# A change to a kernel

A Trainium2 kernel in raw Bass. Each change is traced through the code before it is run; then its result is given, and at the end why.

## The inputs

From the reference program:

~~~python
kernel_name = 'mk_gnn_resnorm_d1_gnn_r64_60270e'
_drawn_inputs = setup_inputs
def setup_inputs(seed: int=0):
    np.random.seed(seed)
    _w = jnp.asarray
    def _rec_inputs():
        import jax
        import jax.numpy as jnp
        _gk = jax.random.key(seed)
        x = -0.000202 + 1 * jax.random.normal(jax.random.fold_in(_gk, 1), (50000, 128), jnp.float32)
        src = jax.random.randint(jax.random.fold_in(_gk, 2), (12500,), 0, 50000, jnp.int32)
        dst = jnp.minimum((50000 * jax.random.uniform(jax.random.fold_in(_gk, 3), (12500,)) ** 2.0).astype(jnp.int32), 49999)
        _o = jnp.argsort(dst, stable=True)
        src = src[_o]
        dst = dst[_o]
        edge_attr_128 = -5.16925e-05 + 1.00005 * jax.random.normal(jax.random.fold_in(_gk, 11), (12500, 128), jnp.float32)
        return (x, src, dst, edge_attr_128)
    x, src, dst, edge_attr_128 = _rec_inputs()
    def _L0_gnn_setup():
        import jax, jax.numpy as jnp
        import numpy as np
        N_NODES = 50000
        N_EDGES = 12500
        X_DIM = 128
        HID = 128
        IN_CH = X_DIM + HID
        OUT_CH = 128
        key = jax.random.key(seed)
        ks = jax.random.split(key, 10)
        x = jax.random.normal(ks[0], (N_NODES, X_DIM), dtype=jnp.float32)
        edge_index = jax.random.randint(ks[1], (2, N_EDGES), 0, N_NODES, dtype=jnp.int64)
        edge_attr = jax.random.normal(ks[2], (N_EDGES, HID), dtype=jnp.float32)
        def lin(k, fan_in, fan_out):
            k1, k2 = jax.random.split(k)
            bound = 1.0 / np.sqrt(fan_in)
            W = jax.random.uniform(k1, (fan_in, fan_out), minval=-bound, maxval=bound, dtype=jnp.float32)
            b = jax.random.uniform(k2, (fan_out,), minval=-bound, maxval=bound, dtype=jnp.float32)
            return (W, b)
        W0, b0 = lin(ks[3], IN_CH, HID)
        W2, b2 = lin(ks[4], HID, HID)
        W3, b3 = lin(ks[5], HID, OUT_CH)
        return {'x': x, 'edge_index': edge_index, 'edge_attr': edge_attr, 'W0': W0, 'b0': b0, 'W2': W2, 'b2': b2, 'W3': W3, 'b3': b3}
    _L0_gnn_all = _L0_gnn_setup()
    _L0_gnn_in = {k: v for k, v in _L0_gnn_all.items() if k in ('W0', 'b0', 'W2', 'b2', 'W3', 'b3')}
    del _L0_gnn_all
    return {'x': x, 'src': src, 'dst': dst, 'edge_attr_128': edge_attr_128, 'L0_gnn_W0': _L0_gnn_in['W0'], 'L0_gnn_b0': _L0_gnn_in['b0'], 'L0_gnn_W2': _L0_gnn_in['W2'], 'L0_gnn_b2': _L0_gnn_in['b2'], 'L0_gnn_W3': _L0_gnn_in['W3'], 'L0_gnn_b3': _L0_gnn_in['b3']}
def setup_inputs(seed=0):
    import zlib
    import numpy as np
    out = dict(_drawn_inputs(seed))
    spreads = {}
    factors = {'L0_gnn_b0': 5.114}
    for name, (base, spread) in spreads.items():
        noise = np.random.default_rng([zlib.crc32(name.encode()), seed]).standard_normal(out[name].shape)
        drawn = base * np.exp(spread * noise) if base else spread * noise
        out[name] = jnp.asarray(drawn.astype(out[name].dtype))
    for name, factor in factors.items():
        out[name] = (out[name] * factor).astype(out[name].dtype)
    return out
~~~

## The kernel

This version passes the check below. Parts that the changes do not touch are left out, as marked.

~~~python
from contextlib import ExitStack
import concourse.bass as bass
from concourse import mybir
ALU = mybir.AluOpType
ACT = mybir.ActivationFunctionType
AX_X = mybir.AxisListType.X
F32 = mybir.dt.float32
BF16 = mybir.dt.bfloat16
I32 = mybir.dt.int32
P = 128
J = 4
EPS = 1e-5
# ... lines 13 to 17 left out
PAD = 2.0 ** 127
def gnn_resnorm(nc, x, src, attr, W0, b0, W2, b2, W3, b3, x_items, pairs, word_rows, key_rows, out):
    N, F = x.shape
    E = src.shape[0]
    EP = 125
    EC = E // EP
    assert F == P and E == EP * EC and EC % J == 0 and EC <= P
    assert N <= KEY_MASK and N < SKIP and E <= 2 ** ID_BITS and E < P * P
    ROWS = J * P
    COLS = J * EP
    ND = -(-N // ROWS)
    NE = EC // J
    WORD_ROWS = -(-E // P)
    ROW_BITS = 9
    assert ROWS == 1 << ROW_BITS
# ... lines 33 to 38 stand in the diff
        ITEMS.append(("edge", g))
        if g < NE - 1:
            ITEMS += [("dense", len(ITEMS) - g - 1 + n) for n in range(DENSE_BETWEEN)]
    LAST = len(ITEMS)
    ITEMS.append(("last", 0))
    NI = len(ITEMS)
    DENSE_AT = [c for c in range(NI) if ITEMS[c][0] == "dense"]
    EDGE_AT = [c for c in range(NI) if ITEMS[c][0] == "edge"]
    assert [ITEMS[c][1] for c in DENSE_AT] == list(range(ND)) and [ITEMS[c][1] for c in EDGE_AT] == list(range(NE))
    LOG = 7
    def distances(k, low, high):
        return [1 << b for b in reversed(range(k)) if low <= b < high]
    first = sum(([("flip", k - 1, 0)] * (k > 1) + [("compare", k, d) for d in distances(k, 0, LOG)]
                 for k in range(1, LOG + 1)), [])
    GROUPS = [first[n:n + 7] for n in range(0, len(first), 7)]
    TURNED_FROM = len(GROUPS)
# ... lines 55 to 60 left out
    NET_AT = [1]
    for group in GROUPS:
        NET_AT.append((NET_AT[-1] + len(group)) % 2)
    SORT_AT = 1
    KEY_AT = SORT_AT + len(GROUPS)
    PAIR_X = {2 + 3 * g // 2: g for g in range(NE)}
    PAIR_ATTR = {2 + g: g for g in range(NE)}
    SUM_LEAD = 1
    SUMS = {EDGE_AT[g] - SUM_LEAD: g for g in range(NE)}
    END_AT = max(SUMS) + 2
    STEPS_END = NI + 5
    FUSED_FROM = 3
    assert max(PAIR_X) + 4 < min(SUMS) and KEY_AT + 5 < min(SUMS) and END_AT <= LAST
    with ExitStack() as ctx:
        def sb(name, shape, dt=F32):
            return ctx.enter_context(nc.sbuf_tensor(name, shape, dt))
        def psum(name):
# ... lines 78 to 88 stand in the diff
        w3 = sb("w3", [P, P])
        w3c = sb("w3c", [P, P])
        b_in = sb("b_in", [P, 3])
        w3_sum = sb("w3_sum", [P, 1])
        w3_mean = sb("w3_mean", [P, 1])
        minus_one = sb("minus_one", [P, 1])
        bias_x = sb("bias_x", [P, 1])
        bias1 = sb("bias1", [P, 1])
        neg_bias1 = sb("neg_bias1", [P, 1])
        bias2 = sb("bias2", [P, 1])
        neg_bias2 = sb("neg_bias2", [P, 1])
        bias_rest = sb("bias_rest", [P, 2])
        bias_low = sb("bias_low", [P, 2], BF16)
        bias_parts = sb("bias_parts", [P, 2, 3])
        bias_rows = sb("bias_rows", [P, 2, P], BF16)
        ones_row = sb("ones_row", [P, J * P], BF16)
        eps = sb("eps", [P, 1])
        diff_i = sb("diff_i", [P, P], I32)
        diff = sb("diff", [P, P])
        prow_i = sb("prow_i", [P, 1], I32)
        prow_f = sb("prow_f", [P, 1])
        ident = sb("ident", [P, P])
        center = sb("center", [P, P])
        zeros = sb("zeros", [P, P])
        next_row = sb("next_row", [P, P])
        first_row = sb("first_row", [P, P])
        last_row = sb("last_row", [P, P])
        word_i = sb("word_i", [P, P], I32)
        edge_id = sb("edge_id", [P, EC], I32)
        word_half = sb("word_half", [P, P], I32)
        word_gray = sb("word_gray", [P, P], I32)
        flips = sb("flips", [P, LOG + 2, P], I32)
        src_i = sb("src_i", [P, EC], I32)
        src_high = sb("src_high", [P, EC], I32)
        net = sb("net", [P, 2, P])
        words = sb("words", [P, EP])
        keyA_i = sb("keyA_i", [P, EP], I32)
        keyA = sb("keyA", [P, EP])
        key_i = sb("key_i", [P, EC], I32)
        key = sb("key", [P, EC])
        edge_i = sb("edge_i", [P, EC], I32)
        dup = sb("dup", [P, 3, EP])
        target = sb("target", [P, EP])
        target_i = sb("target_i", [P, EC], I32)
        end_next = sb("end_next", [P, 1])
        end_before = sb("end_before", [P, 1])
        end_dup = sb("end_dup", [P, 1])
        end_target = sb("end_target", [P, 1])
        end_i = sb("end_i", [P, 2], I32)
        firsts = sb("firsts", [P, EC])
        ends = sb("ends", [P, EC])
        goes_on = sb("goes_on", [P, EC])
        stops = sb("stops", [P, EC])
        end_mask = sb("end_mask", [P, EC])
        keyB = sb("keyB", [P, SLOTS, COLS])
        same = sb("same", [P, 2 * J, EP])
        x_early = sb("x_early", [P, SLOTS, J, P])
        pair_edge = sb("pair_edge", [P, EC, 2 * P])
        dense_need = sb("dense_need", [P, NE], I32)
        x_end = sb("x_end", [P, P])
        sumT = sb("sumT", [P, SUM_SLOTS, COLS])
        end_parts = sb("end_parts", [P, EC, 2])
        tails = sb("tails", [P, EC])
        lastT = sb("lastT", [P, EC])
        last_sum = sb("last_sum", [P, P])
        end_sumT = sb("end_sumT", [P, EC])
        x_sb = sb("x_sb", [P, SLOTS, J * P])
        xT = sb("xT", [P, SLOTS, J * P])
        e1 = sb("e1", [P, 2, J * P])
        e2 = sb("e2", [P, 2, J * P])
# ... lines 159 to 166 stand in the diff
        weights_loaded = sem("weights_loaded")
        src_loaded = sem("src_loaded")
        consts_made = sem("consts_made")
        dve_chain = sem("dve_chain")
        setup_mm = sem("setup_mm")
        b3_ready = sem("b3_ready")
        biases_ready = sem("biases_ready")
        net_done = sem("net_done")
        net_turned = sem("net_turned")
        keyA_ready = sem("keyA_ready")
        keys_stored = sem("keys_stored")
        key_ready = sem("key_ready")
        edge_ready = sem("edge_ready")
        words_stored = sem("words_stored")
        words_loaded = sem("words_loaded")
        words_turned = sem("words_turned")
        key_mm = sem("key_mm")
        target_known = sem("target_known")
        target_turned = sem("target_turned")
        target_ready = sem("target_ready")
        ends_ready = sem("ends_ready")
        same_ready = sem("same_ready")
        same_free = sem("same_free")
        sum_ready = sem("sum_ready")
        parts_ready = sem("parts_ready")
        last_ready = sem("last_ready")
        last_turned = sem("last_turned")
        last_sum_ready = sem("last_sum_ready")
        end_sum_mm = sem("end_sum_mm")
        end_sum_ready = sem("end_sum_ready")
        x_end_loaded = sem("x_end_loaded")
        turn_ready = sem("turn_ready")
        xT_ready = sem("xT_ready")
# ... lines 200 to 209 left out
        log_ready = sem("log_ready")
        seed_ready = sem("seed_ready")
        newton_step = sem("newton_step")
        rstd_ready = sem("rstd_ready")
        o_ready = sem("o_ready")
# ... lines 215 to 224 left out
        def at_least(eng, semaphore, value):
            if value > 0:
                eng.wait_ge(semaphore, value)
        def got(g):
            return 16 * J * (g // SLOTS + 1)
        def is_dense(c):
            return ITEMS[c][0] == "dense"
        def item_in(c):
            return 0 <= c < NI
        def blocks(c):
            return 1 if c == LAST else J
        def rows(c):
            return P if is_dense(c) else EC if c == LAST else EP
# ... lines 238 to 251 left out
        def _(sp):
# ... lines 253 to 262 left out
            def load(d):
                if d >= SLOTS:
                    sp.wait_ge(xT_ready, DENSE_AT[d - SLOTS] + 1)
                sp.dma_start(x_sb[:, d % SLOTS, :], x_items[d * P:(d + 1) * P, :]).then_inc(x_loaded[d % SLOTS], 16)
            def store(d):
                sp.wait_ge(o_ready, DENSE_AT[d] + 1)
# ... lines 269 to 280 left out
                last = min(E, ROWS * (g + 1))
                sp.dma_start(pairs[ROWS * g:last, P:2 * P], attr[ROWS * g:last, :]).then_inc(attr_paired, 16)
            def load_keys(g):
                k = g % SLOTS
                at_least(sp, same_ready, J * (g - SLOTS + 1))
                sp.dma_start(keyB[:, k, :],
                             key_rows[g * COLS:g * COLS + COLS].rearrange("(a e) -> a e", a=1).to_broadcast([P, COLS]))\
                    .then_inc(keyB_loaded[k], 16)
            for c in range(AHEAD):
                load(c)
            for c in range(STEPS_END):
                if c == KEY_AT:
                    sp.wait_ge(net_done, DONE[-1])
                    sp.dma_start(word_rows.rearrange("(c e) -> c e", e=P), net[0:WORD_ROWS, NET_AT[-1], :]).then_inc(words_stored, 16)
                    sp.wait_ge(words_stored, 16)
# ... lines 296 to 303 stand in the diff
                if c in PAIR_ATTR:
                    pair_attr(PAIR_ATTR[c])
                if c in PAIR_X:
                    pair_x(PAIR_X[c])
                if c == KEY_AT + 2:
                    sp.wait_ge(keyA_ready, 1)
                    sp.dma_start(key_rows.rearrange("(c e) -> c e", e=EP), keyA[0:EC, :]).then_inc(keys_stored, 16)
                if c == KEY_AT + 4:
                    sp.wait_ge(keys_stored, 16)
                    for g in range(SLOTS):
                        load_keys(g)
                if c in SUMS and SUMS[c] + SLOTS < NE:
                    load_keys(SUMS[c] + SLOTS)
            confirm(ND - 2)
            confirm(ND - 1)
        @block.gpsimd
        def _(pool):
# ... lines 321 to 325 left out
            def fetch_x(g):
                k = g % SLOTS
                at_least(pool, x_paired[k], 16 * (g // SLOTS))
# ... lines 329 to 333 left out
            def gather(g):
# ... lines 335 to 337 left out
                for c in range(J * g, J * g + J):
                    nc.gpsimd.indirect_dma_start(
                        out=pair_edge[0:EP, c, :], out_offset=None, in_=pairs[:, :],
                        in_offset=bass.IndirectOffsetOnAxis(ap=edge_i[0:EP, c:c + 1], axis=0),
                    ).then_inc(pair_got[k], 16)
            def scatter_out(g):
                need = pool.value_load(dense_need[0:1, g:g + 1], min_val=2, max_val=ND)
                pool.wait_ge(o_ready, EDGE_AT[g] + 1)
                pool.wait_ge(dense_out, need)
                pool.sem_inc(scatter_on, 1)
                for c in range(J * g, J * g + J):
                    nc.gpsimd.indirect_dma_start(
                        out=out[:, :], out_offset=bass.IndirectOffsetOnAxis(ap=target_i[0:EP, c:c + 1], axis=0),
                        in_=pair_edge[0:EP, c, 0:P], in_offset=None, bounds_check=N - 1, oob_is_err=False,
# ... lines 352 to 361 left out
            pool.wait_ge(ends_ready, 1)
# ... lines 363 to 366 left out
            pool.wait_ge(target_ready, 1)
# ... lines 368 to 370 left out
            pool.wait_ge(o_ready, LAST + 1)
            nc.gpsimd.indirect_dma_start(
                out=out[:, :], out_offset=bass.IndirectOffsetOnAxis(ap=end_i[0:EC, 1:2], axis=0),
                in_=x_end[0:EC, :], in_offset=None, bounds_check=N - 1, oob_is_err=False,
            ).then_inc(scattered, 16)
            pool.wait_ge(scattered, 16 * (EC + 1))
        @block.tensor
        def _(pe):
            T = nc.tensor
            def small_products():
                pe.wait_ge(weights_loaded, 16 * 7)
                pe.wait_ge(b3_ready, 1)
                T.matmul(l1_ps[0][:, 0:1], w2[:], minus_one[:], start=True, stop=True)
                T.matmul(l2_ps[0][:, 0:1], center[:], b_in[:, 2:3], start=True, stop=False)
                T.matmul(l2_ps[0][:, 0:1], w3c[:], minus_one[:], start=False, stop=True).then_inc(setup_mm, 1)
                pe.wait_ge(b3_ready, 2)
                T.matmul(z_ps[0][:, 0:1], w0x[:], bias_x[:], start=True, stop=True).then_inc(setup_mm, 1)
# ... lines 388 to 412 stand in the diff
                        if half == 0:
                            pe.wait_ge(pair_got[g % SLOTS], got(g))
                            at_least(pe, sum_ready, g)
# ... lines 416 to 432 stand in the diff
            def layer1(s, c):
                n = cols(c)
                pe.wait_ge(xT_ready, c + 1)
                at_least(pe, h1_ready, c - 1)
                ps = l1_ps[c % 2][:, 0:n]
                alone = is_dense(c) and not fused(s, 1)
                mm = T.matmul(ps, w0x[:], xT[:, c % SLOTS, 0:n], start=True, stop=alone)
                if alone:
                    mm.then_inc(l1_ready, 1)
                elif is_dense(c):
                    add_bias(ps, 0, n, l1_ready)
                elif c == LAST:
                    pe.wait_ge(end_sum_ready, 1)
                    T.matmul(ps, w0e[:], end_sumT[:, :], start=False, stop=True).then_inc(l1_ready, 1)
                else:
                    g = ITEMS[c][1]
                    pe.wait_ge(sum_ready, g + 1)
                    T.matmul(ps, w0e[:], sumT[:, g % SUM_SLOTS, 0:n], start=False, stop=True).then_inc(l1_ready, 1)
            def turn(c):
                q = rows(c)
                if c == LAST:
# ... lines 454 to 465 stand in the diff
                pe.wait_ge(h1_ready, c + 1)
                at_least(pe, h2_ready, c - 1)
                mm = T.matmul(l2_ps[c % 2][:, 0:n], w2[:], h1[:, c % 2, 0:n], start=True, stop=not fused(s, 2))
                if fused(s, 2):
                    add_bias(l2_ps[c % 2][:, 0:n], 1, n, l2_ready)
                else:
                    mm.then_inc(l2_ready, 1)
# ... lines 473 to 481 stand in the diff
            small_products()
            for c in range(STEPS_END):
                if c == FUSED_FROM:
                    pe.wait_ge(biases_ready, 3)
                if c == END_AT:
                    end_sums()
                parts = []
                if item_in(c - 1):
                    parts.append(lambda: layer1(c, c - 1))
                if item_in(c) and not is_dense(c):
                    parts.append(lambda: turn(c))
                if item_in(c - 2):
                    parts.append(lambda: layer2(c, c - 2))
                if item_in(c - 3):
# ... lines 496 to 499 left out
                elif SORT_AT + TURNED_FROM <= c < KEY_AT:
                    beside = [lambda: None, lambda: turn_net(c - SORT_AT - TURNED_FROM)]
                elif c == KEY_AT + 1:
                    beside = [lambda: None, lambda: None, turn_words]
                elif c == KEY_AT + 2:
                    beside = [lambda: None, lambda: None, row_keys]
                elif c == KEY_AT + 3:
                    beside = [lambda: None, lambda: None, turn_target]
                elif c in SUMS:
                    beside = sums(SUMS[c])
                run(parts, beside)
        @block.scalar
        def _(act):
            A = nc.scalar
            def copy_sums(g):
                n = COLS
# ... lines 516 to 522 stand in the diff
                    d = ITEMS[c][1]
                    act.wait_ge(x_loaded[d % SLOTS], 16 * (d // SLOTS + 1))
# ... lines 525 to 531 stand in the diff
                n = cols(c)
                act.wait_ge(ready, c + 1)
                at_least(act, free, c - 1)
                A.activation(e[:, c % 2, 0:n], ps[:, 0:n], ACT.Exp, bias=bias[:, 0:1]).then_inc(done, 1)
            def squares(c):
# ... lines 537 to 552 stand in the diff
                parts = []
                if item_in(c - 1):
                    parts.append(lambda: exp(c - 1, l1_ps[(c - 1) % 2], l1_ready, minus_one if fused(c, 1) and is_dense(c - 1) else bias1, e1,
                                             h1_ready, exp1_ready))
                if item_in(c):
                    parts.append(lambda: turned(c))
                if item_in(c - 2):
                    parts.append(lambda: exp(c - 2, l2_ps[c % 2], l2_ready, minus_one if fused(c, 2) else bias2, e2,
                                             h2_ready, exp2_ready))
                if c in SUMS:
                    parts.append(lambda: copy_sums(SUMS[c]))
                if item_in(c - 3):
                    parts.append(lambda: squares(c - 3))
                run(parts, [])
        @block.vector
        def _(dve):
            chain = [0]
            def link(ins):
                chain[0] += 1
                ins.then_inc(dve_chain, 1)
                dve.wait_ge(dve_chain, chain[0])
            V = nc.vector
            def constants():
                V.memset(zeros[:], 0.0)
                V.memset(minus_one[:], -1.0)
                V.memset(eps[:], EPS)
                V.memset(ones_row[:], 1.0)
                V.memset(net[:, 0, :], PAD)
# ... lines 581 to 583 left out
                link(V.tensor_copy(diff[:], diff_i[:]))
                V.tensor_scalar(ident[:], diff[:], 0.0, None, ALU.is_equal)
                link(V.tensor_scalar(center[:], diff[:], 0.0, -1.0 / P, ALU.is_equal, ALU.add))
            def row_constants():
                V.tensor_scalar(next_row[:], diff[:], 1.0, None, ALU.is_equal)
                V.tensor_scalar(first_row[:], zeros[:], prow_f[:, 0:1], 0.0, ALU.add, ALU.is_equal)
                V.tensor_scalar(last_row[:], zeros[:], prow_f[:, 0:1], float(EP - 1), ALU.add, ALU.is_equal)
            def biases():
                dve.wait_ge(weights_loaded, 16 * 7)
                link(V.reduce_sum(w3_sum[:], w3[:], AX_X))
                link(V.tensor_scalar(w3_mean[:], w3_sum[:], 1.0 / P, None, ALU.mult))
                V.tensor_scalar(w3c[:], w3[:], w3_mean[:, 0:1], None, ALU.subtract).then_inc(b3_ready, 1)
                dve.wait_ge(setup_mm, 1)
                V.tensor_copy(bias_x[:], l2_ps[0][:, 0:1]).then_inc(b3_ready, 1)
                link(V.tensor_scalar(bias2[:], l1_ps[0][:, 0:1], b_in[:, 1:2], None, ALU.add))
                V.tensor_scalar(neg_bias2[:], bias2[:], -1.0, None, ALU.mult)
                dve.wait_ge(setup_mm, 2)
                link(V.tensor_tensor(bias1[:], b_in[:, 0:1], z_ps[0][:, 0:1], ALU.subtract))
                V.tensor_scalar(neg_bias1[:], bias1[:], -1.0, None, ALU.mult).then_inc(biases_ready, 1)
            def split_biases():
                V.tensor_scalar(bias_rest[:, 0:1], bias1[:], 1.0, None, ALU.add)
                link(V.tensor_scalar(bias_rest[:, 1:2], bias2[:], 1.0, None, ALU.add))
                for part in range(3):
                    link(V.tensor_copy(bias_low[:], bias_rest[:]))
                    if part < 2:
                        link(V.tensor_copy(bias_parts[:, :, part], bias_low[:]))
                        link(V.tensor_tensor(bias_rest[:], bias_rest[:], bias_parts[:, :, part], ALU.subtract))
                    else:
# ... lines 612 to 619 stand in the diff
                V.tensor_scalar(flips[:, LOG, :], word_i[:], LOG - 1, SIGN, ALU.logical_shift_right, ALU.logical_shift_left)
                V.tensor_scalar(flips[:, LOG + 1, :], word_i[:], 1, SIGN, ALU.logical_shift_right, ALU.logical_shift_left)
                V.tensor_scalar(edge_id[0:EP, :], edge_id[0:EP, :], TOP, None, ALU.bitwise_or)
                dve.wait_ge(src_loaded, 16)
                link(V.tensor_scalar(src_high[0:EP, :], src_i[0:EP, :], ID_BITS, None, ALU.logical_shift_left))
                V.tensor_tensor(word_gray[:], word_i[:], word_half[:], ALU.bitwise_xor)
                link(V.tensor_tensor(net[0:EP, 0, 0:EC].bitcast(I32), src_high[0:EP, :], edge_id[0:EP, :],
                                     ALU.bitwise_or))
                V.tensor_tensor(net[:, 1, :].bitcast(I32), net[:, 0, :].bitcast(I32), flips[:, LOG + 1, :], ALU.bitwise_xor)\
                    .then_inc(net_done, 1)
                for k in range(LOG):
                    last = V.tensor_scalar(flips[:, k, :], word_gray[:], k, SIGN, ALU.logical_shift_right, ALU.logical_shift_left)
                link(last)
            def sort_group(n):
                half = [NET_AT[n]]
                done = [DONE[n]]
                def one(m):
                    op, k, d = GROUPS[n][m]
                    to = net[:, 1 - half[0], :]
# ... lines 639 to 645 stand in the diff
                    if op == "compare":
                        a, b = (words.rearrange("p (b h d) -> p b h d", h=2, d=d)[:, :, h, :] for h in range(2))
                        low, high = (to.rearrange("p (b h d) -> p b h d", h=2, d=d)[:, :, h, :] for h in range(2))
                        V.tensor_tensor(low, a, b, ALU.min).then_inc(net_done, 1)
                        V.tensor_tensor(high, a, b, ALU.max).then_inc(net_done, 1)
                        done[0] += 2
                    elif op == "flip":
                        mask = flips[:, k if k < LOG else LOG if k == 2 * LOG - 1 else k - LOG, :]
                        V.tensor_tensor(to.bitcast(I32), words.bitcast(I32), mask, ALU.bitwise_xor).then_inc(net_done, 1)
                        done[0] += 1
                    else:
                        V.tensor_copy(to, words).then_inc(net_done, 1)
                        done[0] += 1
                    half[0] = 1 - half[0]
                def some(first, last):
                    def do():
                        for m in range(first, min(last, len(GROUPS[n]))):
                            one(m)
                    return do
# ... lines 665 to 671 stand in the diff
                V.tensor_copy(key[0:EP, :], key_i[0:EP, :]).then_inc(key_ready, 1)
                link(V.tensor_scalar(keyA_i[0:EC, :], words[0:EC, :].bitcast(I32), ID_BITS, KEY_MASK,
                                     ALU.logical_shift_right, ALU.bitwise_and))
                V.tensor_copy(keyA[0:EC, :], keyA_i[0:EC, :]).then_inc(keyA_ready, 1)
                dve.wait_ge(keyA_ready, 1)
                V.tensor_scalar(end_next[0:EC, :], keyA[0:EC, EP - 1:EP], 1.0, None, ALU.add).then_inc(keyA_ready, 1)
                V.tensor_tensor(dup[0:EC, 0, 0:EP - 1], keyA[0:EC, 0:EP - 1], keyA[0:EC, 1:EP], ALU.is_equal)
# ... lines 679 to 685 stand in the diff
                link(V.scalar_tensor_tensor(out=dup[0:EC, 2, :], in0=keyA[0:EC, :], scalar=end_before[0:EC, 0:1],
                                            in1=dup[0:EC, 1, :], op0=ALU.is_equal, op1=ALU.max))
# ... lines 688 to 695 stand in the diff
                V.tensor_tensor(stops[:, 1:EC], ends[:, 1:EC], ends[:, 0:EC - 1], ALU.not_equal)
                link(V.tensor_scalar(end_mask[0:EC, :], ends[0:EC, :], last_key, None, ALU.is_equal))
                V.tensor_copy(end_i[0:EC, 0:1], last_key)
                V.tensor_tensor(goes_on[:, 1:EC], goes_on[:, 1:EC], stops[:, 1:EC], ALU.mult)
                V.tensor_copy(end_i[0:EC, 1:2], end_target[0:EC, :])
                link(V.tensor_copy(dense_need[0:1, :], ends[0:1, J - 1:EC:J]))
                link(V.tensor_scalar(dense_need[0:1, :], dense_need[0:1, :], ROW_BITS, None, ALU.logical_shift_right))
# ... lines 703 to 709 stand in the diff
                        c = J * g + j
                        if j == 0:
                            dve.wait_ge(keyB_loaded[g % SLOTS], 16 * (g // SLOTS + 1))
                        at_least(dve, same_free, c + 1 - 2 * J)
                        V.tensor_scalar(same[0:EP, c % (2 * J), :], keyB[0:EP, g % SLOTS, EP * j:EP * j + EP],
                                        key[0:EP, c:c + 1], None, ALU.is_equal).then_inc(same_ready, 1)
                    return do
                return [one(j) for j in range(J)]
            def keep_parts(g):
                dve.wait_ge(sum_ready, g + 1)
                spans = sumT[:, g % SUM_SLOTS, :].rearrange("p (j q) -> p j q", q=EP)
                V.tensor_copy(end_parts[:, J * g:J * g + J, :], spans[:, :, 0:EP:EP - 1]).then_inc(parts_ready, 1)
            def end_sums():
                dve.wait_ge(parts_ready, NE)
                V.tensor_copy(lastT[:, EC - 1:EC], end_parts[:, EC - 1:EC, 1])
# ... lines 725 to 733 stand in the diff
                if add_first:
                    at_least(dve, used, c - 1)
                    V.scalar_tensor_tensor(out=h[:, c % 2, 0:n], in0=e[:, c % 2, 0:n], scalar=1.0, in1=ps[:, 0:n],
                                           op0=ALU.min, op1=ALU.max).then_inc(done, 1)
                    return
                mins[min_ready] = mins.get(min_ready, 0) + 1
                V.tensor_scalar(e[:, c % 2, 0:n], e[:, c % 2, 0:n], 1.0, bias[:, 0:1], ALU.min, ALU.add).then_inc(min_ready, 1)
                dve.wait_ge(min_ready, mins[min_ready])
                at_least(dve, used, c - 1)
                V.scalar_tensor_tensor(out=h[:, c % 2, 0:n], in0=ps[:, 0:n], scalar=neg_bias[:, 0:1],
                                       in1=e[:, c % 2, 0:n], op0=ALU.max, op1=ALU.add).then_inc(done, 1)
            mins = {}
# ... lines 746 to 756 stand in the diff
                V.scalar_tensor_tensor(out=rstd[0:q, c % 2, 0:b], in0=t, scalar=1.5, in1=y, op0=ALU.add, op1=ALU.mult)\
                    .then_inc(rstd_ready, 1)
            def normalise(c):
                q = rows(c)
                b = blocks(c)
                kind, n = ITEMS[c]
                dve.wait_ge(rstd_ready, c + 1)
                if kind == "dense":
                    at_least(dve, stored[n % SLOTS], 16 * (n // SLOTS))
                    rows_out = o_sb[:, n % SLOTS, :].rearrange("p (j f) -> p j f", j=J)
                elif kind == "edge":
# ... lines 768 to 774 stand in the diff
            biases()
            pack()
            split_biases()
            row_constants()
            for c in range(STEPS_END):
                if c == END_AT:
                    end_sums()
                def first_layer():
                    if item_in(c - 1):
                        elu(fused(c, 1) and is_dense(c - 1), c - 1, l1_ps[(c - 1) % 2], bias1, neg_bias1, e1, exp1_ready, min1_ready, h1,
                            l2_ready, h1_ready)
                def second_layer():
# ... lines 787 to 797 stand in the diff
                if SORT_AT <= c < KEY_AT:
                    beside = sort_group(c - SORT_AT)
                elif c == KEY_AT + 1:
                    beside = [lambda: None, lambda: None, lambda: None, sorted_keys]
                elif c == KEY_AT + 2:
                    beside = [lambda: None, lambda: None, lambda: None, targets]
                elif c == KEY_AT + 3:
                    beside = [lambda: None, lambda: None, lambda: None, keep_target]
                elif c + 1 in SUMS:
                    beside = masks(SUMS[c + 1])
                run([scale, first_layer, output, second_layer], beside)
                if c in SUMS:
                    keep_parts(SUMS[c])
_INS = ['x', 'src', 'edge_attr_128', 'L0_gnn_W0', 'L0_gnn_b0', 'L0_gnn_W2', 'L0_gnn_b2', 'L0_gnn_W3', 'L0_gnn_b3']
def kernel(**inputs):
# ... lines 813 to 824 left out
    turned = _np.concatenate([x_in[n:n + J * P].reshape(P, J, P).transpose(2, 1, 0).reshape(P, J * P) for n in starts])
    arrays["x_items_dram"] = _np.ascontiguousarray(turned)
    x_items = nc.dram_tensor("x_items_dram", turned.shape, _mybir.dt.from_np(turned.dtype), kind="ExternalInput").ap()
# ... lines 828 to 835 left out
~~~

## The check

Each version is built for the chip and then run in the instruction-level simulator with its race detector on. The run must end, and the outputs must be finite and agree with the reference within bounds. A version can fail by a data race, a semaphore race, a deadlock, NaN or inf, wrong values, a read of memory that it has not written, or a refusal by the build. The simulator fills memory that was never written with NaN and refuses most reads of bytes that still belong to an earlier tile.

## Change 1, to the kernel above

~~~diff
--- before.py
+++ after.py
@@ -33,6 +33,7 @@
     SLOTS = 4
     SUM_SLOTS = 5
     AHEAD = 3
+    Z = 3
     DENSE_BETWEEN = 2
     ITEMS = [("dense", d) for d in range(ND - DENSE_BETWEEN * (NE - 1))]
     for g in range(NE):
@@ -78,11 +79,10 @@
             return ctx.enter_context(nc.psum_tensor(name, [P, J * P], F32))
         def sem(name):
             return ctx.enter_context(nc.semaphore(name))
-        turn_ps = psum("turn_ps")
+        side_ps = psum("side_ps")
         l1_ps = [psum(f"l1_ps{k}") for k in range(2)]
         l2_ps = [psum(f"l2_ps{k}") for k in range(2)]
-        z_ps = [psum(f"z_ps{k}") for k in range(2)]
-        sum_ps = psum("sum_ps")
+        z_ps = [psum(f"z_ps{k}") for k in range(Z)]
         w0x = sb("w0x", [P, P])
         w0e = sb("w0e", [P, P])
         w2 = sb("w2", [P, P])
@@ -159,8 +159,8 @@
         h1 = sb("h1", [P, 2, J * P])
         h2 = sb("h2", [P, 2, J * P])
         sq = sb("sq", [P, J, P])
-        ssq = sb("ssq", [P, 2, J])
-        seed = sb("seed", [P, 2, J])
+        ssq = sb("ssq", [P, Z, J])
+        seed = sb("seed", [P, Z, J])
         newton = sb("newton", [P, 2, J])
         rstd = sb("rstd", [P, 2, J])
         o_sb = sb("o_sb", [P, SLOTS, J * P])
@@ -296,8 +296,8 @@
                     sp.dma_start(words[0:EC, :], word_rows[0:E].rearrange("(c e) -> c e", e=EP)).then_inc(words_loaded, 16)
                 if item_in(c) and is_dense(c) and ITEMS[c][1] + AHEAD < ND:
                     load(ITEMS[c][1] + AHEAD)
-                if item_in(c - 4) and is_dense(c - 4):
-                    d = ITEMS[c - 4][1]
+                if item_in(c - 5) and is_dense(c - 5):
+                    d = ITEMS[c - 5][1]
                     store(d)
                     if d >= 2:
                         confirm(d - 2)
@@ -388,25 +388,26 @@
             def turn_biases():
                 pe.wait_ge(biases_ready, 2)
                 for k in range(2):
-                    mm = T.transpose(sum_ps[0:3, k * P:(k + 1) * P], bias_parts[:, k, :], ident[:])
+                    mm = T.transpose(z_ps[2][0:3, k * P:(k + 1) * P], bias_parts[:, k, :], ident[:])
                 mm.then_inc(setup_mm, 1)
             def turn_net(n):
                 pe.wait_ge(net_done, DONE[TURNED_FROM + n])
-                T.transpose(turn_ps[:, (n % 2) * P:(n % 2 + 1) * P], net[:, NET_AT[TURNED_FROM + n], :], ident[:])\
+                T.transpose(side_ps[:, (n % 2) * P:(n % 2 + 1) * P], net[:, NET_AT[TURNED_FROM + n], :], ident[:])\
                     .then_inc(net_turned, 1)
             def turn_words():
                 pe.wait_ge(words_loaded, 16)
-                T.transpose(turn_ps[0:EP, P:P + EC], words[0:EC, :], ident[0:EC, 0:EC]).then_inc(words_turned, 1)
+                T.transpose(side_ps[0:EP, P:P + EC], words[0:EC, :], ident[0:EC, 0:EC]).then_inc(words_turned, 1)
             def row_keys():
                 pe.wait_ge(keyA_ready, 2)
-                T.matmul(turn_ps[0:EC, 3 * P:3 * P + 1], next_row[0:EC, 0:EC], end_next[0:EC, :], start=True, stop=True)\
+                T.matmul(side_ps[0:EC, 3 * P:3 * P + 1], next_row[0:EC, 0:EC], end_next[0:EC, :], start=True, stop=True)\
                     .then_inc(key_mm, 1)
                 pe.wait_ge(key_ready, 1)
-                T.matmul(sum_ps[:, 0:EC], first_row[0:EP, :], key[0:EP, :], start=True, stop=True)
-                T.matmul(sum_ps[:, P:P + EC], last_row[0:EP, :], key[0:EP, :], start=True, stop=True).then_inc(key_mm, 1)
+                T.matmul(side_ps[:, 0:EC], first_row[0:EP, :], key[0:EP, :], start=True, stop=True)
+                T.matmul(side_ps[:, P:P + EC], last_row[0:EP, :], key[0:EP, :], start=True, stop=True).then_inc(key_mm, 1)
             def turn_target():
                 pe.wait_ge(target_known, 1)
-                T.transpose(turn_ps[0:EP, 2 * P:2 * P + EC], target[0:EC, :], ident[0:EC, 0:EC]).then_inc(target_turned, 1)
+                pe.wait_ge(ends_ready, 1)
+                T.transpose(side_ps[0:EP, 2 * P:2 * P + EC], target[0:EC, :], ident[0:EC, 0:EC]).then_inc(target_turned, 1)
             def sums(g):
                 def some(half):
                     def do():
@@ -416,17 +417,20 @@
                         for j in range(2 * half, 2 * half + 2):
                             c = J * g + j
                             pe.wait_ge(same_ready, c + 1)
-                            T.matmul(sum_ps[:, j * EP:(j + 1) * EP], pair_edge[0:EP, c, P:2 * P], same[0:EP, c % (2 * J), :],
+                            T.matmul(side_ps[:, j * EP:(j + 1) * EP], pair_edge[0:EP, c, P:2 * P], same[0:EP, c % (2 * J), :],
                                      start=True, stop=True).then_inc(same_free, 1)
                     return do
                 if g == 0:
-                    pe.wait_ge(ends_ready, 1)
+                    pe.wait_ge(target_ready, 1)
+                else:
+                    pe.wait_ge(xT_ready, EDGE_AT[g - 1] + 1)
                 return [some(0), some(1)]
             def end_sums():
                 pe.wait_ge(last_ready, 1)
-                T.transpose(sum_ps[0:EC, 0:P], lastT[:], ident[:]).then_inc(last_turned, 1)
+                pe.wait_ge(xT_ready, EDGE_AT[-1] + 1)
+                T.transpose(side_ps[0:EC, 0:P], lastT[:], ident[:]).then_inc(last_turned, 1)
                 pe.wait_ge(last_sum_ready, 1)
-                T.matmul(sum_ps[:, P:P + EC], last_sum[0:EC, :], end_mask[0:EC, :], start=True, stop=True)\
+                T.matmul(side_ps[:, P:P + EC], last_sum[0:EC, :], end_mask[0:EC, :], start=True, stop=True)\
                     .then_inc(end_sum_mm, 1)
             def add_bias(ps, k, n, done):
                 T.matmul(ps, bias_rows[0:3, k, :], ones_row[0:3, 0:n], start=False, stop=True).then_inc(done, 1)
@@ -454,12 +458,13 @@
                     pe.wait_ge(x_end_loaded, 16)
                 else:
                     pe.wait_ge(pair_got[ITEMS[c][1] % SLOTS], got(ITEMS[c][1]))
-                if c == EDGE_AT[0]:
-                    pe.wait_ge(target_ready, 1)
-                at_least(pe, xT_ready, c)
+                if c == LAST:
+                    pe.wait_ge(end_sum_ready, 1)
+                else:
+                    pe.wait_ge(sum_ready, ITEMS[c][1] + 1)
                 for j in range(blocks(c)):
                     rows_in = x_end[0:q, :] if c == LAST else pair_edge[0:q, J * ITEMS[c][1] + j, 0:P]
-                    mm = T.transpose(turn_ps[:, j * q:(j + 1) * q], rows_in, ident[0:q, 0:q])
+                    mm = T.transpose(side_ps[:, j * q:(j + 1) * q], rows_in, ident[0:q, 0:q])
                 mm.then_inc(turn_ready, 1)
             def layer2(s, c):
                 n = cols(c)
@@ -473,9 +478,9 @@
             def layer3(c):
                 q = rows(c)
                 pe.wait_ge(h2_ready, c + 1)
-                at_least(pe, o_ready, c - 1)
+                at_least(pe, o_ready, c - Z + 1)
                 for j in range(blocks(c)):
-                    z = z_ps[c % 2][0:q, j * P:(j + 1) * P]
+                    z = z_ps[c % Z][0:q, j * P:(j + 1) * P]
                     T.matmul(z, xT[:, c % SLOTS, j * q:(j + 1) * q], center[:], start=True, stop=False)
                     mm = T.matmul(z, h2[:, c % 2, j * q:(j + 1) * q], w3c[:], start=False, stop=True)
                 mm.then_inc(z_ready, 1)
@@ -516,7 +521,7 @@
                 act.wait_ge(same_free, J * (g + 1))
                 at_least(act, l1_ready, EDGE_AT[g - SUM_SLOTS] + 1 if g >= SUM_SLOTS else 0)
                 at_least(act, parts_ready, g - SUM_SLOTS + 1)
-                A.copy(sumT[:, g % SUM_SLOTS, 0:n], sum_ps[:, 0:n]).then_inc(sum_ready, 1)
+                A.copy(sumT[:, g % SUM_SLOTS, 0:n], side_ps[:, 0:n]).then_inc(sum_ready, 1)
             def turned(c):
                 n = cols(c)
                 if is_dense(c):
@@ -525,7 +530,7 @@
                     turned_x = x_sb[:, d % SLOTS, :]
                 else:
                     act.wait_ge(turn_ready, NE + 1 if c == LAST else ITEMS[c][1] + 1)
-                    turned_x = turn_ps[:, 0:n]
+                    turned_x = side_ps[:, 0:n]
                 at_least(act, z_ready, c - SLOTS + 1)
                 A.activation(xT[:, c % SLOTS, 0:n], turned_x, ACT.Identity, bias=bias_x[:, 0:1]).then_inc(xT_ready, 1)
             def exp(c, ps, ready, bias, e, free, done):
@@ -537,16 +542,16 @@
                 q = rows(c)
                 b = blocks(c)
                 act.wait_ge(z_ready, c + 1)
-                at_least(act, rstd_ready, c - 1)
+                at_least(act, rstd_ready, c - Z + 1)
                 at_least(act, ssq_ready, c)
                 for j in range(b):
-                    t = A.activation(sq[0:q, j, :], z_ps[c % 2][0:q, j * P:(j + 1) * P], ACT.Square,
-                                     scale=float(P) ** -0.5, accum_out=ssq[0:q, c % 2, j:j + 1])
+                    t = A.activation(sq[0:q, j, :], z_ps[c % Z][0:q, j * P:(j + 1) * P], ACT.Square,
+                                     scale=float(P) ** -0.5, accum_out=ssq[0:q, c % Z, j:j + 1])
                 t.then_inc(ssq_ready, 1)
                 act.wait_ge(ssq_ready, c + 1)
-                A.activation(seed[0:q, c % 2, 0:b], ssq[0:q, c % 2, 0:b], ACT.Ln, bias=eps[0:q, 0:1]).then_inc(log_ready, 1)
+                A.activation(seed[0:q, c % Z, 0:b], ssq[0:q, c % Z, 0:b], ACT.Ln, bias=eps[0:q, 0:1]).then_inc(log_ready, 1)
                 act.wait_ge(log_ready, c + 1)
-                A.activation(seed[0:q, c % 2, 0:b], seed[0:q, c % 2, 0:b], ACT.Exp, scale=-0.5).then_inc(seed_ready, 1)
+                A.activation(seed[0:q, c % Z, 0:b], seed[0:q, c % Z, 0:b], ACT.Exp, scale=-0.5).then_inc(seed_ready, 1)
             A.preload_act_table_set("natural_log_exp_and_others")
             act.wait_ge(biases_ready, 1)
             for c in range(STEPS_END):
@@ -612,8 +617,8 @@
                         V.tensor_copy(bias_parts[:, :, part], bias_low[:]).then_inc(biases_ready, 1)
             def keep_biases():
                 dve.wait_ge(setup_mm, 3)
-                V.tensor_copy(bias_rows[0:3, 0, :], sum_ps[0:3, 0:P])
-                V.tensor_copy(bias_rows[0:3, 1, :], sum_ps[0:3, P:2 * P]).then_inc(biases_ready, 1)
+                V.tensor_copy(bias_rows[0:3, 0, :], z_ps[2][0:3, 0:P])
+                V.tensor_copy(bias_rows[0:3, 1, :], z_ps[2][0:3, P:2 * P]).then_inc(biases_ready, 1)
             def pack():
                 dve.wait_ge(consts_made, 4)
                 V.tensor_scalar(word_half[:], word_i[:], 1, None, ALU.logical_shift_right)
@@ -639,7 +644,7 @@
                     if m == 0 and n >= TURNED_FROM:
                         t = n - TURNED_FROM
                         dve.wait_ge(net_turned, t + 1)
-                        words = turn_ps[:, (t % 2) * P:(t % 2 + 1) * P]
+                        words = side_ps[:, (t % 2) * P:(t % 2 + 1) * P]
                     else:
                         dve.wait_ge(net_done, done[0])
                         words = net[:, half[0], :]
@@ -665,7 +670,7 @@
                 return [some(0, 2), some(2, 4), some(4, 6), some(6, 8)]
             def sorted_keys():
                 dve.wait_ge(words_turned, 1)
-                turned = turn_ps[0:EP, P:P + EC].bitcast(I32)
+                turned = side_ps[0:EP, P:P + EC].bitcast(I32)
                 V.tensor_scalar(edge_i[0:EP, :], turned, 2 ** ID_BITS - 1, None, ALU.bitwise_and)
                 link(V.tensor_scalar(key_i[0:EP, :], turned, ID_BITS, KEY_MASK, ALU.logical_shift_right, ALU.bitwise_and))
                 dve.sem_inc(edge_ready, 1)
@@ -679,7 +684,7 @@
             def targets():
                 last_key = keyA[0:EC, EP - 1:EP]
                 dve.wait_ge(key_mm, 1)
-                link(V.tensor_scalar(end_before[0:EC, :], turn_ps[0:EC, 3 * P:3 * P + 1], -1.0, None, ALU.add))
+                link(V.tensor_scalar(end_before[0:EC, :], side_ps[0:EC, 3 * P:3 * P + 1], -1.0, None, ALU.add))
                 link(V.scalar_tensor_tensor(out=dup[0:EC, 1, :], in0=keyA[0:EC, :], scalar=last_key, in1=dup[0:EC, 0, :],
                                             op0=ALU.is_equal, op1=ALU.max))
                 V.tensor_tensor(end_dup[0:EC, :], end_before[0:EC, :], last_key, ALU.is_equal)
@@ -688,8 +693,8 @@
                 V.scalar_tensor_tensor(out=target[0:EC, :], in0=dup[0:EC, 2, :], scalar=SKIP, in1=keyA[0:EC, :],
                                        op0=ALU.mult, op1=ALU.add).then_inc(target_known, 1)
                 dve.wait_ge(key_mm, 2)
-                V.tensor_copy(firsts[:], sum_ps[:, 0:EC])
-                link(V.tensor_copy(ends[:], sum_ps[:, P:P + EC]))
+                V.tensor_copy(firsts[:], side_ps[:, 0:EC])
+                link(V.tensor_copy(ends[:], side_ps[:, P:P + EC]))
                 V.scalar_tensor_tensor(out=end_target[0:EC, :], in0=end_dup[0:EC, :], scalar=SKIP, in1=last_key,
                                        op0=ALU.mult, op1=ALU.add)
                 V.tensor_tensor(goes_on[:, 1:EC], firsts[:, 1:EC], ends[:, 0:EC - 1], ALU.is_equal)
@@ -703,7 +708,7 @@
                 V.tensor_scalar(dense_need[0:1, :], dense_need[0:1, :], 2, ND, ALU.add, ALU.min).then_inc(ends_ready, 1)
             def keep_target():
                 dve.wait_ge(target_turned, 1)
-                V.tensor_copy(target_i[0:EP, :], turn_ps[0:EP, 2 * P:2 * P + EC]).then_inc(target_ready, 1)
+                V.tensor_copy(target_i[0:EP, :], side_ps[0:EP, 2 * P:2 * P + EC]).then_inc(target_ready, 1)
             def masks(g):
                 def one(j):
                     def do():
@@ -725,9 +730,9 @@
                 link(V.tensor_tensor(tails[:, 1:EC], end_parts[:, 1:EC, 0], goes_on[:, 1:EC], ALU.mult))
                 V.tensor_tensor(lastT[:, 0:EC - 1], end_parts[:, 0:EC - 1, 1], tails[:, 1:EC], ALU.add).then_inc(last_ready, 1)
                 dve.wait_ge(last_turned, 1)
-                V.tensor_copy(last_sum[0:EC, :], sum_ps[0:EC, 0:P]).then_inc(last_sum_ready, 1)
+                V.tensor_copy(last_sum[0:EC, :], side_ps[0:EC, 0:P]).then_inc(last_sum_ready, 1)
                 dve.wait_ge(end_sum_mm, 1)
-                V.tensor_copy(end_sumT[:], sum_ps[:, P:P + EC]).then_inc(end_sum_ready, 1)
+                V.tensor_copy(end_sumT[:], side_ps[:, P:P + EC]).then_inc(end_sum_ready, 1)
             def elu(add_first, c, ps, bias, neg_bias, e, exp_ready, min_ready, h, used, done):
                 n = cols(c)
                 dve.wait_ge(exp_ready, c + 1)
@@ -746,11 +751,11 @@
             def root(c):
                 q = rows(c)
                 b = blocks(c)
-                y, t = seed[0:q, c % 2, 0:b], newton[0:q, c % 2, 0:b]
+                y, t = seed[0:q, c % Z, 0:b], newton[0:q, c % 2, 0:b]
                 dve.wait_ge(seed_ready, c + 1)
                 V.scalar_tensor_tensor(out=t, in0=y, scalar=-0.5, in1=y, op0=ALU.mult, op1=ALU.mult).then_inc(newton_step, 1)
                 dve.wait_ge(newton_step, 2 * c + 1)
-                V.scalar_tensor_tensor(out=t, in0=ssq[0:q, c % 2, 0:b], scalar=EPS, in1=t, op0=ALU.add, op1=ALU.mult)\
+                V.scalar_tensor_tensor(out=t, in0=ssq[0:q, c % Z, 0:b], scalar=EPS, in1=t, op0=ALU.add, op1=ALU.mult)\
                     .then_inc(newton_step, 1)
                 dve.wait_ge(newton_step, 2 * c + 2)
                 at_least(dve, o_ready, c - 1)
@@ -768,7 +773,7 @@
                     rows_out = pair_edge[0:EP, J * n:J * n + J, 0:P]
                 else:
                     rows_out = x_end[0:EC, :].rearrange("p (j f) -> p j f", j=1)
-                V.tensor_tensor(rows_out, z_ps[c % 2][0:q, 0:b * P].rearrange("p (j f) -> p j f", j=b),
+                V.tensor_tensor(rows_out, z_ps[c % Z][0:q, 0:b * P].rearrange("p (j f) -> p j f", j=b),
                                 rstd[0:q, c % 2, 0:b].rearrange("p (j a) -> p j a", a=1).to_broadcast([q, b, P]),
                                 ALU.mult).then_inc(o_ready, 1)
             constants()
@@ -787,11 +792,11 @@
                     if item_in(c - 2):
                         elu(fused(c, 2), c - 2, l2_ps[c % 2], bias2, neg_bias2, e2, exp2_ready, min2_ready, h2, z_ready, h2_ready)
                 def scale():
-                    if item_in(c - 4):
-                        root(c - 4)
+                    if item_in(c - 5):
+                        root(c - 5)
                 def output():
-                    if item_in(c - 4):
-                        normalise(c - 4)
+                    if item_in(c - 5):
+                        normalise(c - 5)
                 beside = []
                 if c == 1:
                     keep_biases()
~~~

### Trace

1. The hunks in order.
- `Z = 3`.
- `turn_ps` and `sum_ps` become one `side_ps`, and `z_ps` has three tensors.
- `ssq` and `seed` get Z slots.
- SP stores item c-5 instead of c-4.
- The bias transposes move to `z_ps[2]`.
- `turn_net`, `turn_words`, `row_keys` and `turn_target` write `side_ps`; `turn_target` gains an `ends_ready` wait.
- `sums` waits `target_ready` (g = 0) or `xT_ready`; `end_sums` waits `xT_ready`.
- `turn` waits `sum_ready` or `end_sum_ready`, and loses its `xT_ready` wait.
- `layer3` uses `c % Z` and `o_ready` c-2.
- ACT copies `side_ps`; `squares` uses Z slots and waits `rstd_ready` c-2.
- DVE reads are renamed, and `root` and `normalise` run at c-5.

2. PSUM space. Each tensor is [128, 512] F32, 2 KiB per partition, one bank. Before: 1+2+2+2+1 = 8. After: 1+2+2+3 = 8. It fits. `ssq` and `seed` each grow by 16 bytes per partition, which is negligible.

3. Sizes. N = 50000 gives ND = 98, and EC = 100 gives NE = 25. There are 50 leading dense items, `EDGE_AT[g]` = 50+3g, `EDGE_AT[24]` = 122, LAST = 123 and NI = 124. `STEPS_END` = 129, so the last step is 128 and 128-5 = 123: every item reaches `root` and `normalise`. The last dense item is 121, stored at step 126. No tail is lost.

4. Does the third z slot get reused too early? `layer3(c)` waits `o_ready` >= c-2, so items 0..c-3 are normalised. For c = 3, `o_ready` >= 1 covers item 0, the former user of `z_ps[0]`. For c = 60 it is 58, covering item 57, and 57 % 3 = 60 % 3. For c = 123 it is 121, covering item 120. The ACT square reads precede `ssq_ready`, the seed, `rstd_ready` and then `o_ready`. Closed.

5. `ssq` and `seed`: `squares(c)` waits `rstd_ready` >= c-2, so `root(c-3)` has finished with slot c % 3. `newton` keeps two slots, and `normalise(c-2)` waited `rstd_ready` >= c-1 on DVE before `root(c)` writes the slot. `rstd` keeps `at_least(dve, o_ready, c - 1)`. Right.

6. Could the extra step of lag deadlock? PE at step c+3 runs `layer3(c)`, needing item c-3 normalised, which DVE does at step c+2. ACT `squares(c)` at step c+3 needs `root(c-3)`, also DVE step c+2. SP stores item c-5 at step c, where DVE normalises it. The scatter needs dense outputs that items before the edge supply: at g = 24 all 98 are listed earlier. The body of `confirm` is left out. No printed cycle appears.

7. `z_ps[2]` for the biases. `keep_biases` waits `setup_mm` 3, copies both rows and raises `biases_ready` to 3. PE waits `biases_ready` 3 at step 3, and `layer3(2)` first uses `z_ps[2]` at step 5. The writer precedes the reader under the new name, and the reuse is ordered.

8. `side_ps` during sorting. `turn_net(n)` waits `DONE[TURNED_FROM + n]`, which covers the earlier group's PSUM reading. `turn_words` waits `words_loaded`, which follows the final `net_done`. The old `sum_ps` users start later. Ordered.

9. `row_keys` and `targets`, where two banks have become one. PE runs:
`pe.wait_ge(keyA_ready, 2)`
`T.matmul(side_ps[0:EC, 3 * P:3 * P + 1], ...)` with `key_mm` to 1
`pe.wait_ge(key_ready, 1)`
`T.matmul(side_ps[:, 0:EC], ...)`, then the `side_ps[:, P:P + EC]` one with `key_mm` to 2.
DVE runs `dve.wait_ge(key_mm, 1)`, then reads `side_ps[0:EC, 3 * P:3 * P + 1]` into `end_before`. Is that read ordered with the second and third matmuls?

10. `key_ready` is raised in `sorted_keys` before `keyA_ready`, so PE's second wait is already met once the first is and holds nothing back. DVE waits for 1, not 2; its `key_mm` 2 wait comes only after `target_known`. Neither PE matmul waits for anything from `targets`. DVE may therefore read column 384 on partitions 0..99 while PE writes columns 0..99 and 128..227 on partitions 0..127. The bytes differ, but bank and quadrants 0 to 3 are the same. The Trainium skill's PSUM page says that a TensorE write and a VectorE read in one bank and quadrant collide even on disjoint columns, and that PSUM must be guarded by bank and quadrant, not address. Before the change the later matmuls went to `sum_ps`, another bank. This stays open as an unordered bank access.

11. Does `start=True` harm values there? It clears bits over the bank, not data, and each of the three matmuls is a complete group, so column 384 keeps its value. The fault is in access order, not arithmetic.

12. `turn_target` waits `target_known` and `ends_ready`; the latter is raised after `firsts` and `ends` are copied, so columns 256..355 are written with no reader active.

13. `sums`. For g = 0 `target_ready` follows `keep_target`'s read. For g = 12, `EDGE_AT[11]` = 83, so PE waits `xT_ready` 84 at step 85; ACT supplies it at step 83. For g = 24 it is 120, at step 121. `turn(c)` then waits `sum_ready` g+1, after ACT's `A.copy` of the bank. For g = 0 the order is sums at 49, copy at 49, turn at 50. The removed `xT_ready` wait is replaced through this chain.

14. The end. `END_AT` = 121+2 = 123; PE waits `last_ready` and `xT_ready` 123, given at ACT step 122. `last_sum_ready` precedes the second product, and `turn(LAST)` waits `end_sum_ready`. These handovers alternate fully.

15. Weighing: every shared use of `side_ps` is serialised by a wait except the pair in steps 9 and 10, where DVE's read after `key_mm` 1 has no order with PE's next two writes to the bank. Whether they overlap in time depends on queue progress, but the missing order holds on every schedule. No deadlock or value fault stands ahead of it. The forecast is a race report on the `side_ps` bank at step KEY_AT+2; the remaining doubt is whether the detector counts disjoint columns of one bank.

Verdict before the run: it fails with a data race (chance of passing: 27 in 100).

### Result

The version failed with a data race.

~~~text
PsumBankConflict: PSUM bank conflict (core 0): DVE READ(side_ps) and the earlier PE WRITE(side_ps) both use PSUM bank 0, partitions 0-31, and nothing orders them: the earlier instruction is PE instruction #261 and engine DVE is only synchronized with PE instructions through #259.
Prior Instruction I-2442 :  PE Matmult out=[dt.float32@side_ps_set+128:[[512, 128], [1, 100]]] in=[dt.float32@key_set:[[100, 125], [1, 100]], dt.float32@last_row_set:[[128, 125], [1, 128]]] start_tensor_calc=True stop_tensor_calc=True tile_size=(128, 128) tile_position=(0, 0)  update:S[key_mm]++1
Current Instruction I-7897 : DVE TensorScalarPtr wait:S[key_mm]>=1 out=[dt.float32@end_before_set:[[1, 100], [1, 1]]] in=[dt.float32@side_ps_set+384:[[512, 100], [1, 1]], -1] op0=AluOpType.add reverse0=False op1=AluOpType.bypass reverse1=False apply_transpose=False is_tensor_scalar_addr=False is_scalar_tensor_tensor=False is_tensor_tensor_scan=False negate_second_output=False  update:S[dve_chain]++1
~~~

## Trying a fix

Steps 9 and 10 found this fault: PE #261 is the `last_row` product, #259 the column-384 product that raises `key_mm` to 1. The `end_before` read waits only for that 1. It needs `key_mm` 2, which depends on nothing from `targets`.

~~~diff
--- before.py
+++ after.py
@@ -684,5 +684,5 @@
             def targets():
                 last_key = keyA[0:EC, EP - 1:EP]
-                dve.wait_ge(key_mm, 1)
+                dve.wait_ge(key_mm, 2)
                 link(V.tensor_scalar(end_before[0:EC, :], side_ps[0:EC, 3 * P:3 * P + 1], -1.0, None, ALU.add))
                 link(V.scalar_tensor_tensor(out=dup[0:EC, 1, :], in0=keyA[0:EC, :], scalar=last_key, in1=dup[0:EC, 0, :],
~~~

With `key_mm` at 2 all three `row_keys` matmuls precede the read, and `start=True` leaves column 384's data intact. No cycle arises, since `key_ready` and `keyA_ready` come from `sorted_keys`. `turn_target` still waits for `ends_ready`. The later `key_mm` wait becomes redundant. The other `side_ps` handovers alternate by waits. The remaining risk is a second fault behind this one, perhaps in left-out lines that the extra lag reaches. Chance of passing: 88 in 100.

The patched version passed the check.

The pass confirms that waiting for `key_mm` 2 removes the reported conflict and that no second fault stood behind it in this check; the patched version was not run on a chip. It cures the fault. It gives up the overlap of the `end_before` chain with the two later products. Holding those products behind `target_known` would be another place to mend, since that increment follows the read.

## Why change 1 failed

The deciding rule is in the message and the Trainium skill's PSUM page: order accesses per bank and quadrant, not per address. Before the change the two later products wrote `sum_ps`, another bank, so `key_mm` 1 sufficed. On a chip, overlap raises `PSUM_COLLISION` and can return wrong read data; whether they would overlap in time there was not tested.

The trace in hindsight. The forecast was right. Steps 9 and 10 decided it, and they hold. The recount agrees: ND = 98, NI = 124, `STEPS_END` = 129, and `xT_ready` waits of 84 and 120 for g = 12 and 24. The result settles step 15's doubt: the detector counts disjoint columns of one bank. The pass of the patched version, with the same Z slots and the other `side_ps` handovers unchanged, supports steps 4 to 8 and 12 to 14 as far as the simulator goes. Step 6 left the body of `confirm` open; its finding of no deadlock agrees with that pass. The trace named no second fault, and the run showed none.

To carry over. When PSUM tensors are merged into one bank, recheck each wait that admits a reader after the first of several TensorE writes: each write to that bank and quadrant, even at other columns, must either be covered by that wait or itself be held until the read is done.
